# A change to a kernel

A Trainium2 kernel in raw Bass. Each change is traced through the code before it is run; then its result is given, and at the end why.

## The inputs

From the reference program:

~~~python
kernel_name = 'mk_gnn_resnorm_d4_gnn_r8_2c1adf'
~~~

The reference program's inputs, by name, type and shape:

~~~text
x: float32 [6250, 128]
src: int32 [106250]
dst: int32 [106250]
edge_attr_128: float32 [106250, 128]
edge_type_4: int32 [106250]
edge_weight: float32 [106250]
L0_gnn_u: float32 [64, 128]
L0_gnn_W1a: float32 [256, 256]
L0_gnn_b1a: float32 [256]
L0_gnn_W1b: float32 [256, 128]
L0_gnn_b1b: float32 [128]
L0_gnn_W2a: float32 [384, 256]
L0_gnn_b2a: float32 [256]
L0_gnn_W2b: float32 [256, 128]
L0_gnn_b2b: float32 [128]
L1_gnn_W: float32 [128, 128]
L1_gnn_b: float32 [128]
L1_gnn_Wr: float32 [128, 128]
L1_gnn_br: float32 [128]
L1_gnn_gamma: float32 [128]
L1_gnn_beta: float32 [128]
L2_gnn_W: float32 [128, 128]
L2_gnn_b: float32 [128]
L3_gnn_W1: float32 [4, 128, 128]
L3_gnn_root1: float32 [128, 128]
L3_gnn_b1: float32 [128]
L3_gnn_W2: float32 [4, 128, 128]
L3_gnn_root2: float32 [128, 128]
L3_gnn_b2: float32 [128]
~~~

## The kernel

This version passes the check below. Parts that the changes do not touch are left out, as marked.

~~~python
from contextlib import ExitStack
import numpy as np
import concourse.bass as bass
from concourse import mybir
P = 128
N = 6250
E = 106250
F = 128
HID = 256
RELS = 4
U = 4
GE = U * P
# ... lines 13 to 24 left out
D, S = len(DENSE), len(SPARSE)
# ... lines 26 to 33 left out
CT = 5
CH = CT * P
CHUNKS = -(-N // (2 * CH)) * 2
NP = CHUNKS * CH
NT = NP // P
FRONT = NP - N
WINDOWS = -(-NP // WIN)
SUB = CH // 2
# ... lines 42 to 48 left out
PRIME_BANK = 2
# ... lines 50 to 61 left out
RHI = NT // RANGES
CW = RELS * TW
PIECES = 3
D_UNITS = len(D_PAIRS) * 2 * RANGES
TAKES = D_UNITS * U + D_UNITS // RANGES
UNIT_AT = {PERIOD * (k // (2 * RANGES)) + k % (2 * RANGES): k for k in range(D_UNITS + 1)}
PRIME_PAIR = 4
# ... lines 69 to 75 stand in the diff
X_EVERY, X_FIRST, X_N = 25, 26, 4
X_PAIRS = range(X_FIRST, PAIRS, X_EVERY)
X_COLS = len(X_PAIRS) * PU
X_UNITS = len(X_PAIRS) * 2 * RANGES
X_AT = {X_EVERY * (k // (2 * RANGES)) + k % (2 * RANGES) * X_EVERY // (2 * RANGES): k for k in range(X_UNITS)}
L_PAIRS = [G_PAIRS, [h for h in G_PAIRS if h not in X_PAIRS]]
SLOW_RING = 1
EPS = 1e-5
A_AT = [NT * sum(A_WIDE[:u]) for u in range(U + 1)]
A_BANKS = ((0, 13), (13, 26), (26, 38), (38, 50))
A_CODES, A_STAGES = 2, 2
# ... lines 87 to 90 left out
UNITS = [[k for k in range(BLKS) if it * BODY + (HEAD if it else 0) < LIMIT[k] <= (it + 1) * BODY + HEAD] for it in range(WIDE)]
# ... lines 92 to 99 left out
AX_X = mybir.AxisListType.X
def gnn(nc, x_rows, x_cols, src, dst, first, etype, eweight, ea_cols, W1a, b1a, b2b, biases, weights, out):
    with ExitStack() as ctx:
        def sb(name, shape, dt=F32):
            return ctx.enter_context(nc.sbuf_tensor(name, shape, dt))
        def sem(name):
            return ctx.enter_context(nc.semaphore(name))
        def sems(name, n):
            return [sem(f"{name}{i}") for i in range(n)]
        tables = [nc.dram_tensor("table_pre", [NP, HID], F32).ap(),
                  nc.dram_tensor("table_gcn", [NP, F], F32).ap(),
                  nc.dram_tensor("table_mean", [NP, F], F32).ap(),
                  nc.dram_tensor("table_rel1", [NP * RELS, F], F32).ap(),
                  nc.dram_tensor("table_rel2", [NP * RELS, F], F32).ap()]
# ... lines 114 to 117 left out
        rest = acc[:, 1, 0:NP]
        X = sb("X", [P, NT, F])
# ... lines 120 to 151 left out
        b2b_row = sb("b2b_row", [P, F])
        c2 = sb("c2", [P, 2])
        stat = sb("stat", [P, 32])
        MINL, MAXL, SLOW, FAST, STEP, WOFF, EPSC, NMEAN, SSQ, VAR, RSTD, SCALE, SHIFT, WMIN, WMAX, WNEG, RNDS, STDB, WMAXP, WNEGP, UNTIL, DEV = range(22)
        roundsi = sb("roundsi", [1, 2], I32)
        hist = sb("hist", [P, NT])
        dsc = sb("dsc", [P, NT])
        dtmp = sb("dtmp", [P, NT])
        node_deg, node_some = sb("node_deg", [P, NP // P]), sb("node_some", [P, NP // P])
        bn = sb("bn", [P, 2, CT, 6])
        mv = sb("mv", [P, 2, CT, 2])
        std = sb("std", [P, 2, CT])
# ... lines 164 to 168 left out
        rstd = sb("rstd", [P, 2, CT])
        row_mean, row_half, row_var, row_std, row_rstd, row_shift = (
            sb(f"row_{x}", [P, NT]) for x in ("mean", "half", "var", "std", "rstd", "shift"))
        work = sb("work", [P, 12800])
        def view(at, *shape):
            size = int(np.prod(shape))
            names = "abc"[:len(shape)]
            return work[:, at:at + size].rearrange(
                f"p ({' '.join(names)}) -> p {' '.join(names)}", **dict(zip(names, shape)))
        gat0 = view(0, SLOTS0, U, HID)
        ea = view(8192, EAS, GE)
        hot = view(10240, HOTS, U * WIN)
        hot_lo = work[:, 11264:12288].bitcast(BF16).rearrange("p (s u w) -> p s u w", s=HOTS, u=U)
        hot_hi = work[:, 12288:12288 + HOTS * U * NT // 2].bitcast(BF16).rearrange("p (s u w) -> p s u w", s=HOTS, u=U)
        gat = [view(at, U, F) for at in (0, 512, 1024, 1536, 2048, 2560)]
        late_gat = [view(at, PU, F) for at in (0, 1024, 2048, 6656)]
        late_hot = view(10240, LATE_HOTS, PU * PAIR_WIN)
        split2 = view(3840, 2, CT, F)
        x_flat = X[:, :, :].rearrange("p t f -> p (t f)")
# ... lines 188 to 203 left out
        d_lo = b2b_row[:, 0:D_COLS]
# ... lines 205 to 207 left out
        kept = nc.dram_tensor("kept", [D_UNITS, P, U * RHI * CW], F32).ap()
        d_tmp = [view(12544 + i * D_COLS, D_COLS) for i in range(3)]
# ... lines 210 to 214 left out
        y_sum = view(9824, BT, F)
# ... lines 216 to 218 left out
        x_lo = b2b_row[:, D_COLS:D_COLS + X_COLS]
        staging_x = view(11280 + D_COLS, X_COLS).bitcast(I32)
# ... lines 221 to 223 left out
        staging_f = view(11280, D_COLS).bitcast(I32)
# ... lines 225 to 235 left out
        for k in range(CHUNKS):
            runs = []
            for t in range(CT):
                if (taken + 1) * SPLIT <= min(CH * (k + 2), ACC):
# ... lines 240 to 250 left out
        b_rows = view(3840, BT, F)
        b_xT = view(4096, BLK)
        b_u = view(4352, BLK)
        b_v = view(4608, BLK)
        b_w = view(4864, BLK)
        b_mean = view(5120, BLK)
        b_sum = view(5376, BT, F)
        b_rel = view(5632, BT, RELS * F)
        b_rels = [b_rel, view(6656, BT, RELS * F)]
        b_bn = view(6912, 2, CH)
        b1_xT, b1_u, b1_v, b1_w, b1_mean = (view(3840 + i * 2 * BLK, 2, BLK) for i in range(5))
# ... lines 262 to 268 stand in the diff
        xb = view(8960, 2, CH)
        tsum = view(10240, 2, CT, F)
        rows = view(11520, 2, CT, F)
        parts = late_lo[:, 0, :, :].rearrange("p a c -> p (a c)")
        b1a_parts, b1a_mid = parts[:, 0:HID], parts[:, HID:2 * HID]
        pick, b2b_parts, b2b_mid = (parts[:, 2 * HID + i * P:2 * HID + (i + 1) * P] for i in range(3))
        b1a_rest, b2b_rest = parts[:, 1024:1024 + 2 * HID].bitcast(F32), parts[:, 1024:1024 + 2 * P].bitcast(F32)
        staging_d = view(10240, TILES).bitcast(I32)
        staging_c = view(11072, GROUPS).bitcast(I32)
        bank = [ctx.enter_context(nc.psum_tensor(f"bank{i}", [P, 512], F32)) for i in range(8)]
        A_BANKS_AT = (6, 7)
        D_BANKS = (6, 7)
        s_idx, s_idx2, s_param, s_weight = sem("s_idx"), sem("s_idx2"), sem("s_param"), sem("s_weight")
        s_const, s_ident, s_prep, s_vote, s_marks = sem("s_const"), sem("s_ident"), sem("s_prep"), sem("s_vote"), sem("s_marks")
        s_codes = sem("s_codes")
        s_acc, s_sources = sem("s_acc"), sem("s_sources")
        s_rounds = sem("s_rounds")
        gate = sem("gate")
        gathered = sems("gathered", SLOTS)
        hot_ready, seg_done, accumulated = sem("hot_ready"), sem("seg_done"), sem("accumulated")
        slow0_gathered, slow0_ea = sems("slow0_gathered", SLOW_RING), sems("slow0_ea", SLOW_RING)
        slow0_hot, slow0_seg, slow0_added = sem("slow0_hot"), sem("slow0_seg"), sem("slow0_added")
        slow0_pre, slow0_sum, slow0_relu = sem("slow0_pre"), sem("slow0_sum"), sem("slow0_relu")
        slow_hot, slow_seg, slow_added = sem("slow_hot"), sem("slow_seg"), sem("slow_added")
        setup_step = sem("setup_step")
        pass_done, acc_zero, cleared = sem("pass_done"), sem("acc_zero"), sem("cleared")
        table_stored = [sems(f"table{p}_stored", (4, 2, 1, 2, 1)[p]) for p in range(5)]
        STORED = [None, (16 * CHUNKS // 2,) * 2, (16 * CHUNKS,), (16 * (BLKS - 2), 32), (16 * BLKS,)]
        ea_ready = sems("ea_ready", EAS)
        code_ready, a_filled, a_taken = sem("code_ready"), sem("a_filled"), sem("a_taken")
        a_stored, x_ready = sems("a_stored", A_STAGES), sems("x_ready", 2)
        wide_gathered = sems("wide_gathered", S)
        wide_hot, wide_seg, wide_added = sem("wide_hot"), sem("wide_seg"), sem("wide_added")
        late_gathered = sems("late_gathered", LATE)
        late_ones, late_ready, late_seg, late_added = sem("late_ones"), sem("late_ready"), sem("late_seg"), sem("late_added")
        a_ready, a_used = sems("a_ready", 3), sem("a_used")
# ... lines 305 to 314 stand in the diff
            for k in range(CHUNKS):
                body(k, k % 2, k == CHUNKS - 1)
        def blocks(eng, body):
            for k in range(BLKS):
                body(k, k == BLKS - 1)
        def bcols(k):
            return bass.ds(k * BLK, BLK)
        def X_rows(k):
            return X[:, bass.ds(k * BT, BT), :]
        def later(k, n):
            return not isinstance(k, int) or k >= n
# ... lines 326 to 333 left out
        STEPS = (CHUNKS - 2) // 4
        USES = (STEPS, STEPS, STEPS + 1, STEPS + 1)
        def cols(k, sub=None):
            return bass.ds(k * CH, CH) if sub is None else bass.ds(k * CH + sub * SUB, SUB)
        def node_rows(table, k):
            return table.rearrange("(t p) c -> p t c", p=P)[:, bass.ds(k * CT, CT), :]
        def block_rows(table, k):
            return table.rearrange("(t p) c -> p t c", p=P)[:, bass.ds(k * BT, BT), :]
        xT0_ready = sems("xT0_ready", 4)
        y_done, y_copied = sem("y_done"), sem("y_copied")
        def start_sp(sp):
            sp.dma_start(w1a[:, :, :], W1a.rearrange("(c p) n -> p c n", p=P)).then_inc(s_weight, 16)
            sp.dma_start(b1a_row[:, :], b1a.partition_broadcast(P)).then_inc(s_weight, 16)
            def load(k, slot, use):
                sp.wait_ge(y_done, k + 1)
                sp.sem_inc(gate, 1)
                sp.dma_start(xT0[:, slot, :], x_cols[:, cols(k)]).then_inc(xT0_ready[slot], 16)
# ... lines 351 to 362 left out
        def start_act_params(act):
            act.dma_start(bias[:, :], biases).then_inc(s_param, 16)
            act.dma_start(b2b_row[:, :], b2b.partition_broadcast(P)).then_inc(s_param, 16)
        def start_act_weights(act):
            act.dma_start(w_all[:, :], weights).then_inc(s_param, 16)
        PARAMS = 16 * 3
        def start_pe(pe):
# ... lines 370 to 372 left out
            def body(k, slot, use):
                s = slot % 2
                pe.wait_ge(xT0_ready[slot], use * 16)
                pe.wait_ge(y_copied, k * 3 + 3)
                for t in range(CT):
                    into = bank[3 * s + t // 2][:, t % 2 * HID:(t % 2 + 1) * HID]
                    pe.matmul(into, pick, b1a_parts, start=True, stop=False)
# ... lines 380 to 382 left out
            pe.wait_ge(y_copied, CHUNKS * 3 + 6)
        B1A_DONE = 10
        PLACES_DONE = B1A_DONE + 8
        def start_dve_bias(dve):
            done(dve, dve.memset(pick, 0.0))
            for i in range(3):
                done(dve, dve.memset(pick[32 * i:32 * i + 1, :], 1.0))
            dve.wait_ge(s_weight, 32)
            done(dve, dve.tensor_copy(b1a_parts, b1a_row[:, :]))
            done(dve, dve.tensor_tensor(b1a_rest, b1a_row[:, :], b1a_parts, ALU.subtract))
            done(dve, dve.tensor_copy(b1a_mid, b1a_rest))
            done(dve, dve.tensor_tensor(b1a_rest, b1a_rest, b1a_mid, ALU.subtract))
            done(dve, dve.tensor_copy(b1a_parts[32:64, :], b1a_mid[32:64, :]))
            done(dve, dve.tensor_copy(b1a_parts[64:96, :], b1a_rest[64:96, :]))
        def start_act_store(act):
            def body(k, slot, use):
                s = slot % 2
                act.wait_ge(y_done, k + 5)
                act.wait_ge(table_stored[0][slot], use * 16)
                for b in range(3):
                    n = 2 if b < 2 else 1
                    act.activation(pre_rows[:, slot, 2 * b:2 * b + n, :],
                                   bank[3 * s + b][:, 0:n * HID].rearrange("p (t h) -> p t h", t=n), ACT.Copy).then_inc(y_copied, 1)
                act.wait_ge(y_copied, k * 3 + 9)
                act.dma_start(node_rows(tables[0], k), pre_rows[:, slot, :, :]).then_inc(table_stored[0][slot], 16)
            quads(act, body, lambda: start_act_sources(act))
            act.wait_ge(s_const, CONSTANTS)
            act.activation(acc[:, 2, 0:NP].rearrange("p (t c) -> p t c", c=P), zeros_b[:, :].unsqueeze(1).broadcast_to([P, NT, P]),
                           ACT.Copy).then_inc(s_acc, 1)
            act.activation(acc[:, 2, NP:ACC], zeros_b[:, 0:ACC - NP], ACT.Copy).then_inc(s_acc, 1)
# ... lines 413 to 538 left out
        def slow0_done(eng, before):
            eng.wait_ge(slow0_added, before * GROUPS + PRIME_BANK)
            eng.sem_inc(gate, 1)
        def pass0_pool(pool, before):
            pool.wait_ge(s_sources, 1)
            pool.sem_inc(gate, 1)
            def stored():
                for slot, s in enumerate(table_stored[0]):
                    pool.wait_ge(s, (USES[slot] + 1) * 16)
# ... lines 548 to 606 left out
        def round_setup(dve, p, r, lead, rounds, paired=False):
# ... lines 608 to 612 left out
            if paired:
                first = first.rearrange("p (h o) -> p h o", o=2)[:, :, 0:1].broadcast_to([P, PAIRS, 2])
# ... lines 615 to 617 left out
            dve.tensor_tensor(local[:, :].rearrange("p (g u) -> p g u", u=U),
                              dstf[:, :].rearrange("p (g u) -> p g u", u=U),
                              base[:, :].unsqueeze(2).broadcast_to([P, GROUPS, U]), ALU.subtract).then_inc(s, 1)
# ... lines 621 to 636 left out
        def load_bases(dve, it, slots=BASES):
            return nc.values_load_multi_w_load_instructions(
                basei[0:1, bass.ds(it, slots)], engines=[mybir.EngineType.DVE], min_val=0, max_val=NP,
                skip_runtime_bounds_check_because="counted on chip from node numbers below NP")[1]
        def one_hot_of(dve, g, to):
            mine = local[:, bass.ds(g * U, U)]
            return dve.tensor_tensor(to.rearrange("p (u w) -> p u w", u=U),
                                     iota[:, 0:WIN].unsqueeze(1).broadcast_to([P, U, WIN]),
                                     mine.unsqueeze(2).broadcast_to([P, U, WIN]), ALU.is_equal)
        def one_hot(dve, g, n, q):
            dve.wait_ge(seg_done, n + (1 + SLOTS0 - HOTS))
            hq = q % HOTS
            for u in range(U):
                dve.tensor_scalar(hot[:, hq, u * WIN:(u + 1) * WIN], iota[:, 0:WIN], local[:, bass.ds(g * U + u, 1)], None,
                                  ALU.is_equal)
            for u in range(U):
                dve.tensor_scalar(hot_hi[:, hq, u, :], iota_b[:, 0:NT], src_hi[:, bass.ds(g * U + u, 1)], None, ALU.is_equal)
            for u in range(U):
                ins = dve.tensor_scalar(hot_lo[:, hq, u, :], iota_b[:, :], src_lo[:, bass.ds(g * U + u, 1)], None,
                                        ALU.is_equal)
            ins.then_inc(hot_ready, 1)
        def weighted_hot_of(dve, g, to):
            for u in range(U):
                ins = dve.tensor_scalar(to[:, u * WIN:(u + 1) * WIN], iota[:, 0:WIN], local[:, bass.ds(g * U + u, 1)],
                                        ew[:, bass.ds(g * U + u, 1)], ALU.is_equal, ALU.mult)
            return ins
        def accumulate(dve, at, n, q, ago=0):
            there = acc[:, 0:3, bass.ds(at, WIN)]
            dve.wait_ge(seg_done, n + (1 + SLOTS0 - ago))
            dve.wait_ge(accumulated, n + (PRIME_BANK - ago))
# ... lines 667 to 669 left out
        def codes(dve, g, d, j):
            dve.wait_ge(a_filled, d * 4 + 4)
            for u in range(U):
                ins = dve.tensor_scalar(code[:, j % A_CODES, A_AT[u]:A_AT[u + 1]],
                                        iota_h[:, A_OFF[u]:A_OFF[u] + NT * A_WIDE[u]], codef[:, bass.ds(g * U + u, 1)], None,
                                        ALU.is_equal)
            ins.then_inc(code_ready, 1)
        def slow0_dve(dve, r, it):
# ... lines 678 to 680 left out
            for q in range(BODY):
# ... lines 682 to 690 left out
                    dve.tensor_tensor(g, g, bank[q % 2 * 2 + h][:, :], ALU.add).then_inc(slow0_sum, 1)
                there = acc[:, 0:3, bass.ds(at[q], WIN)]
                dve.wait_ge(slow0_seg, n + q + (1 + SLOTS0))
                dve.wait_ge(slow0_added, n + q + PRIME_BANK)
                dve.tensor_tensor(there, there, bank[4 + q % 2][:, 0:3 * WIN].rearrange("p (c w) -> p c w", c=3), ALU.add
                                  ).then_inc(slow0_added, 1)
# ... lines 697 to 702 stand in the diff
            def body(it):
                n = it * BODY
                at = load_bases(dve, n)
                for q in range(BODY):
                    if q == BASES:
                        at = at + load_bases(dve, n + BASES)
# ... lines 709 to 738 left out
            dve.wait_ge(accumulated, GROUPS + PRIME_BANK)
            dve.sem_inc(pass_done, 1)
        LAST_AGGS = [AGG_AT[g] for g in AGG_AT if g >= GROUPS]
        FILLED_AT = {k: (g // BODY * D + sum(q < g % BODY for q in DENSE)) for g, k in AGG_AT.items()}
        def agg_of(k):
            return bank[0 if k in LAST_AGGS else A_BANKS_AT[0]][:, 0:BLK]
        def block_agg(pe, k):
            if k == 0:
                pe.wait_ge(s_param, PARAMS)
                pe.wait_ge(n0_kept, 1)
            if k not in LAST_AGGS:
                pe.wait_ge(a_taken, (FILLED_AT[k] - 1) * 4 + 5)
            pe.wait_ge(accumulated, PRIME_BANK + LIMIT[k])
            for c in range(2):
                pe.matmul(agg_of(k), w1b[:, c, :], acc[:, c, bcols(k)], start=(c == 0), stop=False)
            pe.matmul(agg_of(k), b1b_diag, acc[:, 2, bcols(k)], start=False, stop=True).then_inc(n0_agg, 1)
        def pass0_pe(pe, before):
# ... lines 756 to 771 left out
            def segment_sum(n, q, last=True):
                hq = q % HOTS
                pe.wait_ge(relu_done if last else slow0_relu, n * 2 + 2)
                pe.wait_ge(hot_ready if last else slow0_hot, n + 1)
                pe.wait_ge(accumulated if last else slow0_added, n + 1)
# ... lines 777 to 784 left out
                if not last:
# ... lines 786 to 791 left out
            def fill(d, q, b):
# ... lines 793 to 797 left out
                if b == 0 and q % SLOTS == 0 and d // D * BODY + q - 1 in AGG_AT:
                    pe.wait_ge(n0_kept, 2 + AGG_AT[d // D * BODY + q - 1])
# ... lines 800 to 844 left out
        def pass0_act(act, before):
# ... lines 846 to 848 left out
            act.wait_ge(s_param, PARAMS - 16)
            act.wait_ge(s_ident, 1)
            act.activation(b1b_diag, ident[:, :], ACT.Copy, scale=bias[:, B1B:B1B + 1]).then_inc(n0_kept, 1)
            def take(it, q, b):
# ... lines 853 to 858 left out
                act.activation(stage[:, j % A_STAGES, lo * AW:hi * AW], bank[A_BANKS_AT[b % 2]][:, 0:(hi - lo) * AW], ACT.Copy
                               ).then_inc(a_taken, 1)
            def relu(n, q, summed, done):
# ... lines 862 to 865 left out
            with act.If(before > 0):
                with act.Fori(0, before) as r:
                    with act.Fori(0, ITERS0) as it:
                        for q in range(BODY):
                            relu((r * ITERS0 + it) * BODY, q, slow0_sum, slow0_relu)
                slow0_done(act, before)
            for it in range(ITERS0):
                for q in range(BODY):
# ... lines 874 to 876 left out
                    relu(it * BODY, q, pre_added, relu_done)
# ... lines 878 to 885 left out
        def keep_agg(act, k):
            act.wait_ge(n0_agg, k + 1)
            act.activation(acc[:, 1, bcols(k)], agg_of(k), ACT.Copy).then_inc(n0_kept, 1)
        def inverse(dve, part):
            at = slice(0, FIRST_CHUNKS * CT) if part == 0 else slice(FIRST_CHUNKS * CT, NT)
# ... lines 891 to 898 left out
        def degree_moves(sp, part):
            lo, hi, at = (0, FIRST_CHUNKS * CH, slice(0, FIRST_CHUNKS * CT)) if part == 0 else (
                FIRST_CHUNKS * CH, NP, slice(FIRST_CHUNKS * CT, NT))
            def take_row():
                sp.wait_ge(accumulated, PRIME_BANK + (LIMIT[-(-hi // BLK) - 1] if part == 0 else GROUPS))
# ... lines 904 to 913 left out
            def spread(i):
                sp.wait_ge(n0_row, part * 48 + 48)
                sp.sem_inc(gate, 1)
                sp.wait_ge(n0_agg, -(-hi // BLK))
# ... lines 918 to 922 left out
        def pass0_sp(sp, before):
            for s in a_stored:
                sp.sem_inc(s, 16)
            def load(n, g, q, done, landed, ring=EAS):
                sp.wait_ge(done, (n + q) * 2 + (2 + 2 * EAS - 2 * ring))
                sp.sem_inc(gate, 1)
                sp.dma_start(ea[:, q % ring, :], ea_cols[:, bass.ds(g * GE, GE)]).then_inc(landed[q % ring], 16)
# ... lines 930 to 945 left out
            for g in range(GROUPS + A_LAG):
                if g in early:
                    early[g]()
                if g < GROUPS:
                    load(g // BODY * BODY, g, g % BODY, pre_done, ea_ready)
                if g >= A_LAG and (g - A_LAG) % BODY in DENSE:
# ... lines 952 to 959 stand in the diff
            else:
                dve.wait_ge(cleared, (p - 1) * BLKS)
            def step(it, n):
                at = load_bases(dve, it * SLOTS)
                for q in range(SLOTS + LAG):
                    if q < SLOTS:
# ... lines 966 to 969 left out
                    if q >= LAG:
                        there = acc[:, 0, bass.ds(at[q - LAG], WIN)]
                        dve.wait_ge(slow_seg, n + (q - LAG + 1 + RING))
                        dve.wait_ge(slow_added, n + (q - LAG + PRIME_BANK))
                        dve.tensor_tensor(there, there, bank[4 + q % 2][:, 0:WIN], ALU.add).then_inc(slow_added, 1)
# ... lines 975 to 980 left out
            dve.wait_ge(slow_added, before * (p * GROUPS) + PRIME_BANK)
            dve.wait_ge(slow_seg, before * (p * GROUPS) + RING)
            dve.sem_inc(gate, 1)
        def slow_pe(pe, p, before):
            if p == 1:
                pe.sem_inc(slow_seg, RING)
            def step(it, r):
                n = (before * (p - 1) + r) * GROUPS + it * SLOTS
                base = GROUPS // SLOTS0 * 16 * U
                for q in range(SLOTS):
# ... lines 991 to 993 left out
                    pe.wait_ge(slow_added, n + q + 1)
# ... lines 995 to 1002 left out
            pe.wait_ge(slow_added, before * (p * GROUPS) + PRIME_BANK)
# ... lines 1004 to 1014 left out
        def wide_dve(dve, p, before, node):
# ... lines 1016 to 1022 left out
            def add(step, at, j):
                there = acc[:, 0, bass.ds(at[SPARSE[j]], WIN)]
# ... lines 1025 to 1027 left out
            def add_dense(step, at, i):
                there = acc[:, 0, bass.ds(at[DENSE[i]], AW)]
# ... lines 1030 to 1061 left out
        def wide_pe(pe, p, before, node):
            slow_pe(pe, p, before)
            if p == 1:
                pe.wait_ge(n0_sum, CHUNKS * 2)
            else:
                pe.wait_ge(m_sum, CHUNKS * 2)
# ... lines 1068 to 1078 left out
            def dense(step, i):
# ... lines 1080 to 1083 left out
                for t in range(lo, hi):
                    if step % WIDE == 0 and (t == lo or t % CT == 0):
                        pe.wait_ge(x3_low, (p - 1) * CHUNKS + t // CT + 1)
# ... lines 1087 to 1174 left out
        def built_setup(dve, of, tmp, first, lo, code_of, w):
            high, rel, rest_w = tmp
# ... lines 1177 to 1233 left out
        def extra_take(dve, k):
            if k:
                dve.wait_ge(x_used, k)
            else:
                dve.wait_ge(table_stored[4][0], STORED[4][0])
# ... lines 1239 to 1337 left out
        def unit_use(pe, p, k):
# ... lines 1339 to 1345 left out
            rows = X if p == 3 else h1
            for t in range(RHI):
                at = k % RANGES * RHI + t
                mm = pe.matmul(bank[D_BANK][:, 0:U * CW].rearrange("p (u c) -> p u c", u=U), rows[:, at, :],
                               late_a[n % 2][:, :, t, :], start=(at == 0), stop=(at == NT - 1))
            mm.then_inc(a_used, 1)
        def clear(dve, k):
            dve.sem_inc(gate, 1)
            dve.tensor_copy(acc[:, 0, bcols(k)].rearrange("p (t c) -> p t c", t=BT),
                            zeros_b[:, :].unsqueeze(1).broadcast_to([P, BT, P])).then_inc(cleared, 1)
# ... lines 1356 to 1364 left out
        def norm_root(act, step, root, k, s, tiles):
            act.wait_ge(step, k * 4 + 2)
            act.activation(std[:, s, 0:tiles], mv[:, s, 0:tiles, 1], ACT.Sqrt, bias=stat[:, EPSC:EPSC + 1]).then_inc(root, 1)
        def norm_apply(dve, step, root, k, s, tiles, x_of, to):
            dve.wait_ge(root, k + 1)
            dve.reciprocal(rstd[:, s, 0:tiles], std[:, s, 0:tiles]).then_inc(step, 1)
            dve.wait_ge(step, k * 4 + 3)
            for j in range(tiles):
                ins = dve.tensor_scalar(to(j), x_of(j), mv[:, s, j, 0:1], rstd[:, s, j:j + 1], ALU.subtract, ALU.mult)
            ins.then_inc(step, 1)
        def x_row(t):
            return X[:, bass.ds(t, 1), :].rearrange("p o f -> p (o f)")
        x3_high, x3_rest, x3_mid, x3_low = (sem(f"x3_{x}") for x in ("high", "rest", "mid", "low"))
# ... lines 1378 to 1380 left out
        def split_high(eng, k, of):
            for own, x in tile_runs(k):
                ins = eng.activation(x[:, :, 0, :], of[:, own, :], ACT.Copy)
            return ins
        def split_rest(eng, k, of, to):
            for own, x in tile_runs(k):
                ins = eng.tensor_tensor(to[:, own, :], of[:, own, :], x[:, :, 0, :], ALU.subtract)
            return ins
        def split_mid(eng, k, of):
            for own, x in tile_runs(k):
                ins = eng.activation(x[:, :, 1, :], of[:, own, :], ACT.Copy)
            return ins
        def split_low(eng, k, of):
            for own, x in tile_runs(k):
                ins = eng.tensor_tensor(x[:, :, 2, :], of[:, own, :], x[:, :, 1, :], ALU.subtract)
            return ins
        def node0_sp(sp):
            sp.wait_ge(pass_done, 1)
            for s in a_stored:
                sp.wait_ge(s, ITERS0 * (D // A_STAGES) * 16 + 16)
# ... lines 1401 to 1413 stand in the diff
            sp.sem_inc(gate, 1)
            sp.dma_start(mean_bias.rearrange("(p o) -> p o", o=1), bias[:, MB:MB + 1]).then_inc(s_mean, 16)
            sp.wait_ge(s_mean, 16)
            sp.sem_inc(gate, 1)
            sp.dma_start(mean_row[:, :], mean_bias.partition_broadcast(P)).then_inc(s_mean, 16)
        def a_load(sp, it, i):
# ... lines 1420 to 1422 left out
        def wide_sp(sp, p, before):
            if p == 1:
                sp.wait_ge(n0_out, CHUNKS)
# ... lines 1426 to 1428 left out
            for it in range(WIDE):
                for i, (lo, hi, slot) in enumerate(A_PARTS):
# ... lines 1431 to 1433 left out
                    if n == 2:
                        sp.wait_ge(x3_low, CHUNKS)
                        sp.sem_inc(gate, 1)
                        for s, n_stored in zip(table_stored[1], STORED[1]):
                            sp.wait_ge(s, n_stored)
                            sp.sem_inc(gate, 1)
                    if n >= len(A_RING):
                        sp.wait_ge(a_used, n - len(A_RING) + 1)
                        sp.sem_inc(gate, 1)
                    a_load(sp, it, i)
        def node0_pool(pool):
# ... lines 1445 to 1464 stand in the diff
            pe.wait_ge(s_ident, 1)
            pe.wait_ge(pass_done, 1)
            pe.wait_ge(a_taken, ITERS0 * D * 4 + 2)
            for c in range(2):
                mm = pe.matmul(bank[7][:, c:c + 1], w2a[:, 2, c * F:(c + 1) * F], bias[:, U0:U0 + 1], start=True, stop=True)
# ... lines 1470 to 1479 stand in the diff
                    for sub in range(2):
                        mm = pe.matmul(bank[hid_bank(k, c, sub)][:, 0:SUB], w2a[:, 1, c * F:(c + 1) * F],
# ... lines 1482 to 1488 stand in the diff
                pe.wait_ge(n0_relu, k * 4 + 4)
                if not last:
                    own_part(k + 1, 1)
                if later(k, 1):
# ... lines 1493 to 1506 stand in the diff
            chunks(pe, body)
        def hid_bank(k, c, sub):
            return sub + (4 if c else 2 if k % 2 == 0 else 0)
        def node0_act(act):
            def scaled(k, s):
                act.wait_ge(n0_step, k * 4 + 4)
                if later(k, 2):
                    act.wait_ge(table_stored[1][s], (k - s) * 8)
                act.sem_inc(gate, 1)
                for j in range(CT):
                    t = k * CT + j
                    ins = act.activation(rows[:, s, j, :], x_row(t), ACT.Copy, scale=dsc[:, bass.ds(t, 1)])
                ins.then_inc(n0_rows, 1)
            def high(k, s):
                act.wait_ge(n0_rows, k + 1)
                act.wait_ge(n0_aggT, min(k + 2, CHUNKS) * 2)
# ... lines 1523 to 1529 stand in the diff
                    for sub in range(2):
                        act.activation(h2T[:, s, c * CH + sub * SUB:c * CH + (sub + 1) * SUB],
                                       bank[hid_bank(k, c, sub)][:, 0:SUB], ACT.Relu, bias=c2[:, c:c + 1]).then_inc(n0_relu, 1)
                if later(k, 1):
                    norm_root(act, n0_step, n0_root, k - 1, 1 - s, CT)
                if k == 0:
                    by_row()
                if k == 2:
                    give_row()
                if k == 3:
# ... lines 1540 to 1555 stand in the diff
            take_row, by_row, give_row, spread = degree_moves(act, 1)
            take_row()
            act.preload_act_table(ACT.Sqrt)
            act.wait_ge(n0_dsc, 1)
            act.activation(dtmp[:, :], dsc[:, :], ACT.Sqrt).then_inc(n0_dsc, 1)
            act.wait_ge(n0_dsc, 3)
            chunks(act, body)
        def node0_dve(dve):
            def mean_of(k, s):
                dve.wait_ge(n0_kept, 1 + -(-(k + 1) * CH // BLK))
                dve.wait_ge(n0_spread, 16 * SPREADS + 16 * (k == FIRST_CHUNKS))
                if later(k, 2):
                    dve.wait_ge(n0_hid, 2 * (k - 1))
                for sub in range(2):
                    dve.tensor_tensor(aggT[:, s, sub * SUB:(sub + 1) * SUB], acc[:, 1, cols(k, sub)], acc[:, 2, cols(k, sub)],
                                      ALU.mult).then_inc(n0_aggT, 1)
            def applied(k, s):
# ... lines 1573 to 1583 stand in the diff
                if k == 1:
# ... lines 1585 to 1596 stand in the diff
                dve.wait_ge(n0_sum, k * 2 + 2)
# ... lines 1598 to 1610 stand in the diff
            dve.wait_ge(n0_dsc, 2)
            dve.reciprocal(dsc[:, :], dtmp[:, :]).then_inc(n0_dsc, 1)
            chunks(dve, body)
        (n1_turn, n1_xT, n1_res, n1_mean, n1_mm, n1_relu, n1_y, n1_bn, n1_one, n1_root, n1_u) = (
            sem(f"n1_{x}") for x in ("turn", "xT", "res", "mean", "mm", "relu", "y", "bn", "one", "root", "u"))
        n1_rs = sems("n1_rs", 2)
# ... lines 1617 to 1622 stand in the diff
            for lo, hi in ((0, FIRST_CHUNKS), (FIRST_CHUNKS, CHUNKS)):
                act.dma_start(rs_row[lo * CH:hi * CH].rearrange("(p t) -> p t", p=P), dtmp[:, lo * CT:hi * CT]).then_inc(n0_row, 16)
            act.wait_ge(n0_row, 128)
            def spread(k):
                if k >= 2:
                    act.wait_ge(n1_mean, k - 1)
                    act.sem_inc(gate, 1)
                act.dma_start(b1_w[:, k % 2, :], rs_row[k * BLK:(k + 1) * BLK].partition_broadcast(P)).then_inc(n1_rs[k % 2], 16)
            def residual(k):
# ... lines 1632 to 1634 left out
                act.activation(b1_xT[:, k % 2, :], bank[0][:, 0:BLK], ACT.Copy).then_inc(n1_xT, 1)
# ... lines 1636 to 1651 left out
        def node1_turn(pe, k):
# ... lines 1653 to 1656 left out
            else:
                pe.wait_ge(n0_step, CHUNKS * 4)
            for j in range(BT):
                mm = pe.transpose(bank[0][:, j * P:(j + 1) * P], X[:, k * BT + j, :], ident[:, :])
# ... lines 1661 to 1679 left out
        def node1_y(dve, k):
# ... lines 1681 to 1684 left out
            dve.tensor_tensor(rest[:, bcols(k)], b1_u[:, k % 2, :], b1_v[:, k % 2, :], ALU.add).then_inc(n1_y, 1)
            dve.wait_ge(n1_y, k + 1)
            skip = 0 if k else FRONT
            dve.bn_stats(bn_y[:, k, :], rest[:, k * BLK + skip:(k + 1) * BLK]).then_inc(n1_bn, 1)
# ... lines 1689 to 1706 left out
        m_u, m_turn, m_sum, m_bn, m_step, m_root, m_row, m_row2 = (
            sem(f"m_{x}") for x in ("u", "turn", "sum", "bn", "step", "root", "row", "row2"))
        def batch_norm_dve(dve):
# ... lines 1710 to 1719 left out
            dve.tensor_tensor(stat[:, SHIFT:SHIFT + 1], bias[:, BETA:BETA + 1], stat[:, SHIFT:SHIFT + 1],
                              ALU.subtract).then_inc(n1_one, 1)
# ... lines 1722 to 1738 left out
            dve.wait_ge(m_bn, CHUNKS)
# ... lines 1740 to 1761 left out
            def low(k):
                dve.wait_ge(x3_mid, CHUNKS + k + 1)
                split_low(dve, k, split2[:, k % 2, :, :]).then_inc(x3_low, 1)
            for k in range(CHUNKS):
                dve.wait_ge(x3_high, CHUNKS + k + 1)
                dve.wait_ge(x3_low, CHUNKS + max(k - 1, 0))
                split_rest(dve, k, X[:, k * CT:(k + 1) * CT, :], split2[:, k % 2, :, :]).then_inc(x3_rest, 1)
# ... lines 1769 to 1774 left out
        def batch_norm_act(act):
# ... lines 1776 to 1778 left out
            def body(k, s, last):
# ... lines 1780 to 1782 left out
                act.activation(b_bn[:, s, :], rest[:, cols(k)], ACT.Identity, bias=stat[:, SHIFT:SHIFT + 1],
                               scale=stat[:, SCALE:SCALE + 1]).then_inc(m_u, 1)
            chunks(act, body)
            act.wait_ge(m_step, M_VAR)
            act.activation(row_std[:, :], row_var[:, :], ACT.Sqrt, bias=stat[:, EPSC:EPSC + 1], scale=1.0 / F).then_inc(m_root, 1)
            act.wait_ge(m_step, M_SHIFT)
            def apply(k, s, last):
                for t in range(ON_DVE, CT):
                    t = k * CT + t
                    ins = act.activation(x_row(t), x_row(t), ACT.Identity, bias=row_shift[:, bass.ds(t, 1)],
                                         scale=row_rstd[:, bass.ds(t, 1)])
                ins.then_inc(m_row2, 1)
            chunks(act, apply)
            def mid(k):
                act.wait_ge(x3_rest, CHUNKS + k + 1)
                split_mid(act, k, split2[:, k % 2, :, :]).then_inc(x3_mid, 1)
            act.wait_ge(m_row2, CHUNKS)
            for k in range(CHUNKS):
                act.wait_ge(m_row, k + 1)
                split_high(act, k, X[:, k * CT:(k + 1) * CT, :]).then_inc(x3_high, 1)
# ... lines 1803 to 1815 left out
        def batch_norm_sp(sp):
# ... lines 1817 to 1820 left out
            sp.wait_ge(m_turn, CHUNKS)
            sp.sem_inc(gate, 1)
            a_load(sp, 0, 0)
            def store(k, s, last):
# ... lines 1825 to 1828 left out
                sp.dma_start(node_rows(tables[2], k), X[:, bass.ds(k * CT, CT), :]).then_inc(table_stored[2][0], 16)
            chunks(sp, store)
        rel_xT, rel_root_mm, rel_mm, rel_emptied = (sem(f"rel_{x}") for x in ("xT", "root_mm", "mm", "emptied"))
# ... lines 1832 to 1852 left out
        def rel_act(act, p, i, k):
# ... lines 1854 to 1858 left out
            if slot and k > BLKS - 3:
                act.wait_ge(table_stored[p][1], 16)
            elif k and not slot:
                act.wait_ge(table_stored[p][0], (k - (k == BLKS - 2 and not i)) * 16)
            for t in range(1 if i else BT):
                act.wait_ge(rel_mm, rel_mms(i, k) + t + 1)
                act.activation(b_rels[slot][:, t, :], bank[2 + t][:, :], ACT.Copy).then_inc(rel_emptied, 1)
# ... lines 1866 to 1871 left out
        def rel2_act_rest(act, k):
            act.wait_ge(rel_mm, rel_mms(1, k) + 2)
            act.activation(b_rel[:, 1, :], bank[second(k)][:, :], ACT.Copy).then_inc(rel_emptied, 1)
# ... lines 1875 to 1879 left out
        def late3_sp(sp):
            for h in range(PAIRS + 4):
# ... lines 1882 to 1887 left out
                for b in due(h, 3):
                    sp.wait_ge(rel_emptied, emptied(1, b + 1))
                    sp.sem_inc(gate, 1)
                    sp.dma_start(rel_rows(4, b), b_rel).then_inc(table_stored[4][0], 16)
        (n2_mm, n2_min, n2_exp, n2_u, n2_z, n2_sum, n2_step, n2_root, n2_turn2) = (
            sem(f"n2_{x}") for x in ("mm", "min", "exp", "u", "z", "sum", "step", "root", "turn2"))
# ... lines 1894 to 1897 left out
        def node2_mm(pe, u):
            first, last = UNITS[u][0], UNITS[u][-1]
# ... lines 1900 to 1915 left out
        def node2_act(act):
# ... lines 1917 to 1921 left out
            def root(u):
# ... lines 1923 to 1925 left out
            def relations(k):
# ... lines 1927 to 1929 left out
                act.activation(u_xT, bank[0][:, 0:BLK], ACT.Copy).then_inc(rel_xT, 1)
# ... lines 1931 to 1933 left out
                act.dma_start(rel_rows(3, k), b_rels[other(0, k)]).then_inc(table_stored[3][other(0, k)], 16)
# ... lines 1935 to 1947 left out
        def node2_sums(dve, u):
# ... lines 1949 to 1964 left out
            dve.tensor_tensor(u_z[:, 0:n, :], u_z[:, 0:n, :], u_min[:, 0:n, :], ALU.subtract).then_inc(n2_u, 1)
# ... lines 1966 to 2014 left out
        n3_xT, n3_root = sem("n3_xT"), sem("n3_root")
        def late_act(act, p, first, node):
            act.wait_ge(s_marks, p + 1)
            for h in range(PAIRS + LATE_HOTS + 2):
                if h in L_PAIRS[p - 3]:
# ... lines 2020 to 2028 left out
                    for u in range(PU):
                        t = h * PU + u
                        ins = act.activation(hot3[:, u, :], hot3[:, u, :], ACT.Relu, bias=ew[:, t:t + 1],
                                             scale=src_lo[:, t:t + 1])
# ... lines 2033 to 2036 left out
        def node3_act(act):
            act.preload_act_table(ACT.Sqrt)
            def turned(k):
# ... lines 2040 to 2042 left out
                act.activation(b_v, bank[0][:, 0:BLK], ACT.Copy).then_inc(n3_xT, 1)
# ... lines 2044 to 2087 left out
        n4_u = sem("n4_u")
        out_stored = sem("out_stored")
        def node4_sum(dve, k):
# ... lines 2091 to 2093 left out
            dve.tensor_tensor(b_xT, acc[:, 0, bcols(k)], rest[:, bcols(k)], ALU.add).then_inc(n4_u, 1)
# ... lines 2095 to 2236 left out
~~~

## The check

Each version is built for the chip and then run in the instruction-level simulator with its race detector on. The run must end, and the outputs must be finite and agree with the reference within bounds. A version can fail by a data race, a semaphore race, a deadlock, NaN or inf, wrong values, a read of memory that it has not written, or a refusal by the build. The simulator fills memory that was never written with NaN and refuses most reads of bytes that still belong to an earlier tile.

## Change 1, to the kernel above

~~~diff
--- before.py
+++ after.py
@@ -69,7 +69,6 @@
 PADDED = TILES - -(-E // P)
 EARLY = 2
 FIRST_CHUNKS = CHUNKS - 1
-BIASED = 3
 SPREADS = 3
 INV_AT = LIMIT[-(-FIRST_CHUNKS * CH // BLK) - 1] + LAG + EAS + 3
 AGG_AT = {next(g for g in range(GROUPS + SLOTS) if g % SLOTS == SLOTS - 1 and g > LIMIT[k]): k for k in range(BLKS)}
@@ -262,7 +261,8 @@
         u_z, u_min = view(3840, UNIT, F), view(4608, UNIT, F)
         u_xT = view(5376, BLK)
         aggT = view(3840, 2, CH)
-        xT = view(5120, 2, CH)
+        xT = view(0, 4, CH)
+        low_rows = view(5120, 2, CT, F)
         h2T = view(6400, 2, 2 * CH)
         xT0 = view(5120, 4, CH)
         pre_rows = view(0, 4, CT, HID)
@@ -305,10 +305,9 @@
         x_taken, x_used, x_summed = (sem(f"x_{x}") for x in ("taken", "used", "summed"))
         s_mean = sem("s_mean")
         pre_done, pre_added, relu_done = sem("pre_done"), sem("pre_added"), sem("relu_done")
-        (n0_agg, n0_kept, n0_aggT, n0_hid, n0_relu, n0_out, n0_step, n0_root, n0_rows, n0_c2, n0_dsc, n0_sum, n0_x) = (
-            sem(f"n0_{x}") for x in ("agg", "kept", "aggT", "hid", "relu", "out", "step", "root", "rows", "c2", "dsc", "sum", "x"))
+        (n0_agg, n0_kept, n0_aggT, n0_hid, n0_relu, n0_out, n0_step, n0_root, n0_rows, n0_c2, n0_dsc, n0_sum, n0_b2b) = (
+            sem(f"n0_{x}") for x in ("agg", "kept", "aggT", "hid", "relu", "out", "step", "root", "rows", "c2", "dsc", "sum", "b2b"))
         n0_inv, n0_row, n0_spread = (sem(f"n0_{x}") for x in ("inv", "row_moved", "spread"))
-        n0_xT = sems("n0_xT", 2)
         n0_inv_nt = sem("n0_inv_nt")
         block = ctx.enter_context(nc.Block())
         def chunks(eng, body):
@@ -697,6 +696,7 @@
         def pass0_dve(dve, before):
             dve.sem_inc(accumulated, PRIME_BANK)
             dve.sem_inc(slow0_added, PRIME_BANK)
+            dve.sem_inc(slow_added, PRIME_BANK)
             dve.memset(stat[:, WOFF:WOFF + 1], 0.0).then_inc(setup_step, 1)
             dve.sem_inc(pre_added, PRIME_PAIR)
             dve.sem_inc(slow0_sum, PRIME_PAIR)
@@ -952,8 +952,6 @@
                     store((g - A_LAG) // BODY * D + DENSE.index((g - A_LAG) % BODY))
         A_LAG = 7
         def slow_dve(dve, p, before):
-            if p == 1:
-                dve.sem_inc(slow_added, PRIME_BANK)
             dve.memset(stat[:, WOFF:WOFF + 1], 0.0).then_inc(setup_step, 1)
             if p == 1:
                 dve.wait_ge(acc_zero, 1)
@@ -1401,13 +1399,13 @@
             sp.sem_inc(gate, 1)
             x_tiles = x_rows.rearrange("(t p) f -> p t f", p=P)
             def load(k, s, last):
-                if later(k, 2):
-                    sp.wait_ge(n0_hid, 2 * (k - 1))
+                if later(k, 4):
+                    sp.wait_ge(n0_hid, 2 * (k - 3))
                 sp.sem_inc(gate, 1)
-                sp.dma_start(xT[:, s, :], x_cols[:, cols(k)]).then_inc(n0_xT[s], 16)
+                sp.dma_start(xT[:, k % 4, :], x_cols[:, cols(k)]).then_inc(xT0_ready[k % 4], 16)
                 if k == 0:
                     sp.dma_start(X[:, 0:2 * CT, :], x_tiles[:, 0:2 * CT, :]).then_inc(x_ready[0], 16)
-                if k == 1:
+                if k == 3:
                     sp.dma_start(X[:, 2 * CT:, :], x_tiles[:, 2 * CT:, :]).then_inc(x_ready[1], 16)
             chunks(sp, load)
             sp.wait_ge(s_param, PARAMS)
@@ -1445,20 +1443,10 @@
             pool.wait_ge(n0_agg, BLKS)
             pool.sem_inc(gate, 1)
             pool.memset(acc[:, 0, :], 0.0).then_inc(acc_zero, 1)
-            def biased(k):
-                if k in (0, 2):
-                    pool.wait_ge(x_ready[k // 2], 16)
-                    pool.sem_inc(gate, 1)
-                x = X[:, bass.ds(k * CT, CT), :]
-                pool.tensor_tensor(x, x, b2b_row[:, :].unsqueeze(1).broadcast_to([P, CT, F]), ALU.add).then_inc(n0_x, 1)
-            for k in range(BIASED):
-                biased(k)
             def store(k, s, last):
                 pool.wait_ge(n0_rows, k + 1)
                 pool.sem_inc(gate, 1)
                 pool.dma_start(node_rows(tables[1], k), rows[:, s, :, :]).then_inc(table_stored[1][s], 16)
-                if k + BIASED < CHUNKS:
-                    biased(k + BIASED)
             chunks(pool, store)
         def node0_pe(pe):
             pe.wait_ge(s_param, PARAMS)
@@ -1470,10 +1458,12 @@
             mm.then_inc(n0_c2, 1)
             for k in LAST_AGGS:
                 block_agg(pe, k)
+            def x_cols_loaded(k):
+                return (USES[k % 4] + k // 4 + 1) * 16
             def own_part(k, c):
                 for sub in range(2):
                     pe.matmul(bank[hid_bank(k, c, sub)][:, 0:SUB], w2a[:, 0, c * F:(c + 1) * F],
-                              xT[:, k % 2, sub * SUB:(sub + 1) * SUB], start=True, stop=False)
+                              xT[:, k % 4, sub * SUB:(sub + 1) * SUB], start=True, stop=False)
             def body(k, s, last):
                 pe.wait_ge(n0_aggT, k * 2 + 2)
                 for c in range(2):
@@ -1482,7 +1472,7 @@
                                        aggT[:, s, sub * SUB:(sub + 1) * SUB], start=False, stop=True)
                     mm.then_inc(n0_hid, 1)
                 if not last:
-                    pe.wait_ge(n0_xT[1 - s], ((k + 1) // 2 + 1) * 16)
+                    pe.wait_ge(xT0_ready[(k + 1) % 4], x_cols_loaded(k + 1))
                     if k:
                         pe.wait_ge(n0_relu, k * 4 - 2)
                     own_part(k + 1, 0)
@@ -1493,14 +1483,16 @@
                     pe.wait_ge(n0_sum, k * 2)
                 else:
                     pe.wait_ge(n0_dsc, 1)
+                    pe.wait_ge(n0_b2b, 6)
                 for t0, n, b in TILES_IN:
                     for j in range(n):
+                        pe.matmul(bank[b][:, j * F:(j + 1) * F], pick, b2b_parts, start=True, stop=False)
                         for c in range(2):
                             at = c * CH + (t0 + j) * P
                             mm = pe.matmul(bank[b][:, j * F:(j + 1) * F], h2T[:, s, at:at + P], w2b[:, c, :],
-                                           start=(c == 0), stop=(c == 1))
+                                           start=False, stop=(c == 1))
                 mm.then_inc(n0_out, 1)
-            pe.wait_ge(n0_xT[0], 16)
+            pe.wait_ge(xT0_ready[0], x_cols_loaded(0))
             own_part(0, 0)
             pe.wait_ge(n0_kept, 1 + BLKS)
             own_part(0, 1)
@@ -1523,7 +1515,7 @@
                 split_high(act, k, rows[:, s, :, :]).then_inc(x3_high, 1)
             def mid_of(k, s):
                 act.wait_ge(x3_rest, k + 1)
-                split_mid(act, k, tsum[:, s, :, :]).then_inc(x3_mid, 1)
+                split_mid(act, k, low_rows[:, s, :, :]).then_inc(x3_mid, 1)
             def body(k, s, last):
                 for c in range(2):
                     act.wait_ge(n0_hid, 2 * k + c + 1)
@@ -1540,16 +1532,19 @@
                     spread(0)
                     act.dma_start(inv_nt[:, :], inv_row.rearrange("(t p) -> p t", p=P), allow_slow_non_contiguous=True
                                   ).then_inc(n0_inv_nt, 16)
+                if later(k, 3):
+                    mid_of(k - 3, 1 - s)
                 if later(k, 2):
+                    scaled(k - 2, s)
+                    high(k - 2, s)
+                if last:
+                    scaled(k - 1, 1 - s)
+                    norm_root(act, n0_step, n0_root, k, s, CT)
+                    high(k - 1, 1 - s)
+                    scaled(k, s)
                     mid_of(k - 2, s)
-                if later(k, 1):
-                    scaled(k - 1, 1 - s)
-                    high(k - 1, 1 - s)
-                if last:
-                    norm_root(act, n0_step, n0_root, k, s, CT)
-                    scaled(k, s)
+                    high(k, s)
                     mid_of(k - 1, 1 - s)
-                    high(k, s)
                     mid_of(k, s)
             for k in LAST_KEPT:
                 keep_agg(act, k)
@@ -1573,11 +1568,12 @@
                 norm_apply(dve, n0_step, n0_root, k, s, CT, lambda j: tsum[:, s, j, :], lambda j: x_row(k * CT + j))
             def rest(k, s):
                 dve.wait_ge(x3_high, k + 1)
-                dve.wait_ge(x3_low, k)
-                split_rest(dve, k, rows[:, s, :, :], tsum[:, s, :, :]).then_inc(x3_rest, 1)
+                if k >= 2:
+                    dve.wait_ge(x3_low, k - 1)
+                split_rest(dve, k, rows[:, s, :, :], low_rows[:, s, :, :]).then_inc(x3_rest, 1)
             def low(k):
                 dve.wait_ge(x3_mid, k + 1)
-                split_low(dve, k, tsum[:, k % 2, :, :]).then_inc(x3_low, 1)
+                split_low(dve, k, low_rows[:, k % 2, :, :]).then_inc(x3_low, 1)
             def body(k, s, last):
                 if not last:
                     mean_of(k + 1, 1 - s)
@@ -1585,12 +1581,9 @@
                     inverse(dve, 1)
                 if later(k, 1):
                     applied(k - 1, 1 - s)
-                if later(k, 2):
-                    low(k - 2)
                 dve.wait_ge(n0_out, k + 1)
-                dve.wait_ge(n0_x, k + 1)
-                if later(k, 2):
-                    dve.wait_ge(x3_low, k - 1)
+                if k in (0, 2):
+                    dve.wait_ge(x_ready[k // 2], 16)
                 for t0, n, b in TILES_IN:
                     dve.tensor_tensor(tsum[:, s, t0:t0 + n, :], bank[b][:, 0:n * F].rearrange("p (t f) -> p t f", f=F),
                                       X[:, bass.ds(k * CT + t0, n), :], ALU.add).then_inc(n0_sum, 1)
@@ -1598,13 +1591,28 @@
                 norm_stats(dve, n0_step, k, s, CT, lambda j: tsum[:, s, j, :])
                 if last:
                     applied(k, s)
-                if later(k, 1):
+                if later(k, 3):
+                    low(k - 3)
+                if later(k, 2):
+                    rest(k - 2, s)
+                if last:
+                    low(k - 2)
                     rest(k - 1, 1 - s)
-                if last:
                     low(k - 1)
                     rest(k, s)
                     low(k)
             mean_of(0, 0)
+            dve.wait_ge(s_param, PARAMS)
+            dve.tensor_copy(b2b_parts, b2b_row[:, :]).then_inc(n0_b2b, 1)
+            dve.wait_ge(n0_b2b, 1)
+            dve.tensor_tensor(b2b_rest, b2b_row[:, :], b2b_parts, ALU.subtract).then_inc(n0_b2b, 1)
+            dve.wait_ge(n0_b2b, 2)
+            dve.tensor_copy(b2b_mid, b2b_rest).then_inc(n0_b2b, 1)
+            dve.wait_ge(n0_b2b, 3)
+            dve.tensor_tensor(b2b_rest, b2b_rest, b2b_mid, ALU.subtract).then_inc(n0_b2b, 1)
+            dve.tensor_copy(b2b_parts[32:64, :], b2b_mid[32:64, :]).then_inc(n0_b2b, 1)
+            dve.wait_ge(n0_b2b, 5)
+            dve.tensor_copy(b2b_parts[64:96, :], b2b_rest[64:96, :]).then_inc(n0_b2b, 1)
             dve.wait_ge(n0_c2, 1)
             dve.tensor_tensor(c2[:, :], bank[7][:, 0:2], bias[:, B2A0:B2A1 + 1], ALU.add)
             dve.tensor_scalar(dsc[:, :], hist[:, :], 1.0, None, ALU.max).then_inc(n0_dsc, 1)
@@ -1617,6 +1625,7 @@
         def node1_act(act):
             act.wait_ge(n0_step, CHUNKS * 4)
             act.wait_ge(n0_inv_nt, 16)
+            act.wait_ge(x3_low, CHUNKS)
             act.preload_act_table(ACT.Sqrt)
             act.activation(dtmp[:, :], node_deg[:, :], ACT.Sqrt).then_inc(n1_root, 1)
             act.wait_ge(n1_root, 1)
~~~

### Trace

**Step 1. Inventory, in diff order.**
- `BIASED` is removed.
- `xT` becomes `view(0, 4, CH)`; new `low_rows = view(5120, 2, CT, F)`.
- `n0_x` and the two `n0_xT` go; `n0_b2b` comes.
- `slow_added` is primed in `pass0_dve` instead of `slow_dve`.
- SP loads x columns into slot `k % 4`, counted on `xT0_ready`; the second X load moves to k == 3.
- Pool loses `biased` and its waits on `x_ready`.
- PE reads `xT[:, k % 4]`, waits by `x_cols_loaded`, and adds the bias by a `pick` matmul that opens each tile's group.
- ACT delays `scaled`, `high` and `mid_of` by one chunk, with a new tail for the last chunk; `mid_of` reads `low_rows`.
- DVE `rest` and `low` use `low_rows`, one chunk later, with a new tail; DVE waits on `x_ready` itself and builds `b2b_parts`.
- `node1_act` waits for `x3_low` at CHUNKS.

**Step 2. Sizes.** CH = 640, CHUNKS = 10, NP = 6400, NT = 50. `xT` covers words 0..2560 of `work`, `low_rows` 5120..6400. `aggT` is 3840..5120, `h2T` 6400..8960, `tsum` 10240..11520, `rows` 11520..12800. These are disjoint.

**Step 3. Who else holds 0..2560?** `gat0` holds 0..8192 in pass 0, and SP begins node 0 with `sp.wait_ge(pass_done, 1)`, which follows `accumulated` at GROUPS + PRIME_BANK. Pass 1's `gat` slots need `tables[1]`. Its last store needs `n0_rows` 10, then `n0_step` 40, then `n0_out` 10, which follows every PE read of `xT`.

**Step 4. Counts on `xT0_ready`.** STEPS = 2, so USES = (2, 2, 3, 3), ten uses in all. `quads` is left out, but `use * 16` on the PE fits USES as per-slot totals. Chunk 0 waits 48, chunk 4 waits 64, chunk 9 (slot 1) waits (2+2+1)*16 = 80. Load 4 is issued after `n0_hid` ≥ 2, so chunk 0's reads are over and its count was observed. Load 9 waits for 12, which is chunk 5 in the same slot. The DMA counts cannot mix.

**Step 5. X loads.** `x_ready[0]` covers tiles 0..9, chunks 0 and 1; DVE waits at k = 0. `x_ready[1]` covers the rest and is waited at k = 2. It is issued with load 3, which has no `n0_hid` wait, so no cycle forms.

**Step 6. Bias on the PE.** `pick` has ones in rows 0, 32 and 64. DVE writes high, rest, mid, rest again, then rows 32..63 and 64..95. Waits at 1, 2, 3 and 5 separate the dependent instructions: the last copy reads `b2b_rest`, written by the fourth, and value 5 needs both the fourth and fifth. PE waits for 6. Columns 640..768, 768..896 and 1024..1280 of `parts` are disjoint. What else uses `late_lo` during pass 0 is left out. Does a `start=True` for tile j = 1 harm tile 0 of the same bank? The Trainium skill's PSUM page says `first_mm` clears bits and not data, and tile 0's group is already complete.

**Step 7. Earlier priming of `slow_added`.** PE can now leave `slow_pe` with before = 0 before DVE finishes node 0. `wide_pe` then waits for `n0_sum` at 20, so the DVE bank reads are over, and `dense` waits for `x3_low` per chunk. The hidden-layer banks were read before the last `n0_out`. No printed line loses its order.

**Step 8. `low_rows` against later writers.** ACT's `spread` loads `b1_w` at 5376..5888, inside `low_rows`; the new `act.wait_ge(x3_low, CHUNKS)` stands before it. The places of the A ring are left out.

**Step 9. `low_rows` slot reuse.** `rest(k)` waits for `x3_low` ≥ k-1 when k ≥ 2, so `low(k-2)` has finished reading that slot. At k = 7 this is 6, `low(5)`, in slot 1. This holds.

**Step 10. `rows` slot reuse, steady state.** `scaled(k, s)` writes `rows[:, s]`. Earlier readers of that slot are the Pool store of chunk k-2, `high(k-2)` on ACT, and `rest(k-2)` on DVE. The store is covered by `table_stored[1][s]` ≥ (k-s)*8. Is `rest` covered? In ACT body(5), `mid_of(2)` waits for `x3_rest` ≥ 3, then `scaled(3)` overwrites chunk 1's rows; `rest(1)` is done. In body(2) and body(3), `scaled(0)` and `scaled(1)` have no predecessor.

**Step 11. `rows` slot reuse, last trip.** ACT body(9), s = 1, issues after the `norm_root` of chunk 8:
- `mid_of(6)`, waiting for `x3_rest` ≥ 7
- `scaled(7)` and `high(7)` on slot 1
- `scaled(8)` on slot 0, which needs `rest(6)`, covered by the 7 above
- `norm_root` of 9, `high(8)`
- `scaled(9, 1)`, writing `rows[:, 1]`
- `mid_of(7)`, the first wait for `x3_rest` ≥ 8.

Chunk 7's rows are in slot 1, and their DVE reader is `rest(7)`, which reports `x3_rest` = 8. So `scaled(9)` precedes the only ACT wait on that value. Do its own waits cover it? They are `n0_step` ≥ 40 and `table_stored[1][1]` ≥ 64. The store count covers the DMA read only.

**Step 12. Does `n0_step` 40 imply `rest(7)`?** DVE body(9) issues `applied(8)`, the sums, `norm_stats`, then `applied(9)`, whose last `tensor_scalar` brings `n0_step` to 40. Only after it come `low(6)` and `rest(7)`. So 40 is reached before `rest(7)` is even issued, while ACT is released by that value to write `rows[:, 1]`. `high(8)` waits only for `n0_rows` and `n0_aggT`, and gives nothing about `rest(7)`.

The earlier version ran `mid_of(k-2)` before its `scaled` calls in body(9), and that carried this order. Here DVE reads `rows[:, 1]` of chunk 7 while ACT writes chunk 9 into the same bytes, ordered by no semaphore. The engines run in parallel.

**Step 13. Tail progress.** `rest(8)` needs `x3_high` 9, from `high(8)`, before `scaled(9)`. `low(7)` needs `x3_mid` 8, after `scaled(9)`, which needs step 40 and `table_stored[1][1]` 64. `rest(9)` needs `high(9)`, which follows `mid_of(7)`. No cycle is found.

**Step 14. Weighing.** The unordered pair `scaled(9)` and `rest(7)` on `rows[:, 1]` exists on every schedule, and both are released by the same point on DVE. The race detector should report it before any output is compared; wrong low parts of chunk 7 would be the later symptom. Forecast: a data race.

Verdict before the run: it fails with a data race (chance of passing: 4 in 100).

### Result

The version failed with a data race.

~~~text
RaceCondition: Single-core race (core 0)
WRITE(work) without proper synchronization with prior op READ(work) which is DVE instruction #4167, but this WRITE is only synchronized with DVE instructions through #4163.
Prior Instruction I-68120 : DVE TensorTensor wait:S[x3_low]>=6 out=[dt.float32@work_set+5760:[[12800, 128], [1, 512]]] in=[dt.float32@work_set+12160:[[12800, 128], [1, 512]], dt.bfloat16@acc_set+35872:[[38832, 128], [384, 4], [1, 128]]] op=AluOpType.subtract 
Current Instruction I-32291 : ACT Activation out=[dt.float32@work_set+12160:[[12800, 128], [1, 128]]] in=[dt.float32@X_set+5760:[[6400, 128], [1, 128]], 0, dt.float32@dsc_set+45:[[50, 128], [1, 1]], 0] func=ActivationFunctionType.Copy 
~~~

## Trying a fix

Steps 11 and 12 found this fault. The ACT WRITE at work+12160 is `scaled(9)` in `rows` slot 1; the DVE READ, #4167, is chunk 7's `split_rest`, waiting for `x3_low` 6. `n0_step` orders ACT only through #4163, so `mid_of(k - 2, s)` must come first.

~~~diff
--- before.py
+++ after.py
@@ -1542,6 +1542,6 @@
                     norm_root(act, n0_step, n0_root, k, s, CT)
                     high(k - 1, 1 - s)
+                    mid_of(k - 2, s)
                     scaled(k, s)
-                    mid_of(k - 2, s)
                     high(k, s)
                     mid_of(k - 1, 1 - s)
~~~

`mid_of(7)` waits for `x3_rest` 8, so `rest(7)` has finished before `scaled(9)` writes. No cycle forms: `rest(7)` needs `applied(9)`, whose root precedes this wait, plus `high(7)` and `low(6)`, which needs only `mid_of(6)`. The steady trips keep their order. The remaining risk is a fault that this one hid, chiefly an A ring slot, in left-out lines, over the `low_rows` words 5120 to 6400, read until `x3_low` 10. That seems less likely than a pass. Chance of passing: 88 in 100.

The patched version passed the check.

The pass confirms that `rest(7)` now ends before `scaled(9)` writes; the patched version was not run on a chip. It is a cure that keeps the whole change. It gives up letting `scaled(9)`, and with it Pool's last store, run beside DVE's `low(6)` and `rest(7)`. A wait in `scaled(k, s)` for `x3_rest` at k - 1, for k of 2 or more, would serve too; for chunk 9 that is 8. The A ring risk in the forecast was a guess at left-out lines.

## Why change 1 failed

The deciding rule comes from the code and from the Trainium skill's overview: engines run in parallel and only semaphores order them. Before the change, `mid_of(k - 2, s)` stood ahead of both `scaled` calls on the last trip, so its wait for `x3_rest` protected the slot.

A chip is exposed as well: `rest(7)` may subtract from chunk 9's rows and leave wrong mid and low parts (not run).

The trace in hindsight. Steps 11 and 12 decided it, and both hold. Recounted: store total 4*16 = 64, `n0_step` 9*4 + 4 = 40, chunk 9's x count (2 + 2 + 1)*16 = 80. Steps 4, 6 and 8 touch left-out lines (`quads`, other users of `late_lo`, the places of the A ring). The patched version keeps the `xT`, bias and `slow_added` changes and passes, so those doubts are settled for the simulator only. No second fault showed.

To carry over. When a pipeline's stages are reordered, and above all in a hand-written last trip, check for each reuse of a slot that every reader, on every engine, is ordered before the overwrite, directly or through a chain of waits; a wait that moved later in the stream may have been the only one that covered it.
